# A change to a kernel

A Trainium2 kernel in raw Bass. Each change is traced through the code before it is run; then its result is given, and at the end why.

## The kernel

This version passes the check below. Parts that the changes do not touch are left out, as marked.

~~~python
# ... lines 1 to 6 stand in the diff
F16 = mybir.dt.float16
I32 = mybir.dt.int32
ALU = mybir.AluOpType
ACT = mybir.ActivationFunctionType
AX = mybir.AxisListType
EPS = 1e-5
# ... lines 13 to 15 left out
TS = 7
WIN = 10
WC = 3
RING = 4
F16_TOP = 2.0 ** 14
def pipeline(eng, slots, depth, unroll, stage):
# ... lines 22 to 30 left out
def build_gnn_ffn(nc, x, src, dst, gnn_w, gnn_b, gnn_gamma, gnn_beta, ffn_ln_w, ffn_ln_b, ffn_w, ffn_b, out):
    N, D = x.shape
    E = src.shape[0]
    L = gnn_w.shape[0]
    KC = D // P
    T = -(-N // P)
    LAST = N - (T - 1) * P
# ... lines 38 to 42 left out
    G = T // TS
# ... lines 44 to 49 left out
    KEYS = WIN * T
    root = ExitStack()
    with root:
        def sem(name):
            return root.enter_context(nc.semaphore(name))
        def sb(stack, name, shape, dt=F32):
            return stack.enter_context(nc.sbuf_tensor(name, shape, dt))
        def ps(stack, name, shape, dt=F32):
            return stack.enter_context(nc.psum_tensor(name, shape, dt))
        def dram(name, shape, dt):
            return nc.dram_tensor(name, shape, dt, kind="Internal").ap()
        def row(buf, t):
            return buf[:, bass.ds(t, 1), :].rearrange("p a d -> p (a d)")
        state = sb(root, "state", [P, T, D])
        mv = sb(root, "mv", [P, T, 2])
        rstd = sb(root, "rstd", [P, T])
        neg_half = sb(root, "neg_half", [P, T])
        eps_tile = sb(root, "eps_tile", [P, TS])
        ident = sb(root, "ident", [P, P])
# ... lines 69 to 76 left out
        count_tab = dram("count_tab", [T, P, T * P], F16)
        range_tab = dram("range_tab", [T, 2], F32)
        h_tab = dram("h_tab", [T * P, D], F32)
        gnn = root.enter_context(ExitStack())
        dinv = sb(gnn, "dinv", [P, T])
        degs = sb(gnn, "degs", [P, T])
        scale_up = sb(gnn, "scale_up", [P, L, T])
        scale_down = sb(gnn, "scale_down", [P, L, T])
# ... lines 85 to 87 left out
        iota_part = sb(gnn, "iota_part", [P, 1])
        ident_h = sb(gnn, "ident_h", [P, P], F16)
        ones_h = sb(gnn, "ones_h", [P, 1], F16)
        half_tile = sb(gnn, "half_tile", [P, 2, L])
# ... lines 92 to 97 stand in the diff
        part_done, key_done, minmax_done, tabs_stored = sem("part_done"), sem("key_done"), sem("minmax_done"), sem("tabs_stored")
        stat_done, base_made = sem("stat_done"), sem("base_made")
        thr_loaded, most_loaded, find, idx_made, rows_got, start_stored, start_loaded = (
            sem(s) for s in ("thr_loaded", "most_loaded", "find", "idx_made", "rows_got", "start_stored", "start_loaded"))
        bound, bound_pe, bound_pool = sem("bound"), sem("bound_pe"), sem("bound_pool")
        starts = sb(gnn, "starts", [1, W_ALL], I32)
        with ExitStack() as ph:
# ... lines 105 to 114 left out
            with nc.Block() as block:
# ... lines 116 to 146 left out
                def _(act):
                    for i in range(L):
                        act.dma_start(w_gnn[:, i, :, :],
                                      gnn_w[i, :, :].rearrange("(k p) d -> p k d", p=P)).then_inc(params_loaded, 16)
# ... lines 151 to 157 stand in the diff
                    g.iota(w_base[:, :], [[WIN, WPT]], base=0, channel_multiplier=P,
                           allow_small_or_imprecise_dtypes=True).then_inc(base_made, 1)
                    g.iota(iota_row[:, :], [[1, P]], base=0, channel_multiplier=0, allow_small_or_imprecise_dtypes=True)
                    g.iota(iota_h[:, :], [[1, KEYS]], base=0, channel_multiplier=0, allow_small_or_imprecise_dtypes=True)
# ... lines 162 to 169 left out
                    g.affine_select(out=ident[:, :], in_=ident[:, :], compare_op=ALU.not_equal, fill=1.0,
                                    base=0, pattern=[[-1, P]], channel_multiplier=1).then_inc(const_set, 1)
# ... lines 172 to 224 left out
                def _(pool):
                    pool.wait_ge(idx_made, 1)
                    for g in range(WG):
                        nc.gpsimd.indirect_dma_start(got[:, g, :], None, dst_tab[:, :],
                                                     bass.IndirectOffsetOnAxis(idx[:, g:g + 1], 0)).then_inc(rows_got, 16)
                    pool.wait_ge(bound, 3 * L + 2)
                    nc.gpsimd.tensor_tensor(norm[:, :, :], norm[:, :, :], half_tile[:, :, :], ALU.pow).then_inc(bound_pool, 1)
                @block.tensor
                def _(pe):
                    pe.wait_ge(bound, L)
                    nc.tensor.matmul(wsum_ps[:, :], ones_f[:, :], wsum[:, :], start=True, stop=True).then_inc(bound_pe, 1)
# ... lines 236 to 304 left out
                def is_tile(t):
                    return not isinstance(t, int) or 0 <= t < T
                def late(t, n):
                    return not isinstance(t, int) or t >= n
# ... lines 309 to 400 left out
                def _(dve):
                    nc.vector.tensor_reduce(part_sum[:, :], degs[:, :], AX.X, ALU.add).then_inc(total_made, 1)
                    dve.wait_ge(total_done, 1)
                    nc.vector.tensor_scalar(flag[:, :], total_ps[0:1, :], float(E), None, ALU.is_equal).then_inc(flag_made, 1)
                @block.tensor
                def _(pe):
                    pe.wait_ge(total_made, 1)
                    nc.tensor.matmul(total_ps[:, :], ones_f[:, :], part_sum[:, :], start=True, stop=True).then_inc(total_done, 1)
        def counted(eng):
            return eng.value_load(flag[0:1, 0:1], min_val=0, max_val=1)
        h_stack = gnn.enter_context(ExitStack())
        h_split = sb(h_stack, "h_split", [P, T, 2 * D], F16)
        strips = sb(h_stack, "strips", [P, RING, T * P], F16)
# ... lines 414 to 517 left out
                def _(pool):
                    with pool.If(counted(pool) == 0):
                        nc.gpsimd.iota(kup, [[1, CH]], base=1, channel_multiplier=0,
                                       allow_small_or_imprecise_dtypes=True)
                        nc.gpsimd.iota(kdown, [[-1, CH]], base=CH, channel_multiplier=0,
                                       allow_small_or_imprecise_dtypes=True).then_inc(kdown_set, 1)
# ... lines 524 to 552 left out
        with nc.Block() as block:
            @block.vector
            def _(dve):
                nc.vector.tensor_scalar(degs[:, :], degs[:, :], 1.0, None, ALU.add).then_inc(deg1_made, 1)
                dve.wait_ge(dinv_made, 1)
                for i in range(L):
                    nc.vector.tensor_scalar(scale_up[:, i, :], dinv[:, :], sigma[:, i, 0:1], None, ALU.mult)
                    nc.vector.tensor_scalar(scale_down[:, i, :], dinv[:, :], sigma[:, i, 1:2], None, ALU.mult)
            @block.gpsimd
            def _(pool):
# ... lines 563 to 589 stand in the diff
            v.tensor_scalar(xr, row(state, t), mv[:, tt, 0:1].rearrange("p a c -> p (a c)"), rstd[:, tt],
                            ALU.subtract, ALU.mult).then_inc(dch, 1)
            if i > 0:
                dve.wait_ge(dch, base + 1)
                v.tensor_tensor(xr, xr, rows3[:, i - 1, 1, :], ALU.mult).then_inc(dch, 1)
                dve.wait_ge(dch, base + 2)
# ... lines 596 to 604 stand in the diff
            bd = 0 if i == 0 else T + (i - 1) * T * per
            with ExitStack() as ph:
                xr = sb(ph, f"{nm}_xr", [P, 2, D])
                xt = sb(ph, f"{nm}_xt", [P, 2, KC, P])
                xt_ps = ps(ph, f"{nm}_xt_ps", [P, 2, 512])
                h_ps = ps(ph, f"{nm}_h_ps", [P, 2, 512])
                with nc.Block() as block:
                    def is_tile(t):
                        return not isinstance(t, int) or 0 <= t < T
                    def late(t, n):
# ... lines 615 to 689 stand in the diff
                def steps(eng, body, tail=None):
                    with eng.Fori(0, T) as t:
                        s0 = entry(eng, t, 0, 0, T * CH)
                        n = entry(eng, t, 1, 1, CH)
                        k0 = entry(eng, t, 2, 0, CH - 1)
                        with eng.Fori(0, n) as j:
                            body(t, s0 + j, k0 + j)
                        if tail:
                            tail(t)
# ... lines 699 to 766 stand in the diff
                            dve.wait_ge(whole_made, T)
                            dve.wait_ge(h_stored, 16 * T)
                            dve.sem_inc(free, 1)
# ... lines 770 to 789 left out
                    def _(pool):
                        with pool.If(counted(pool) == 0):
                            pool.wait_ge(h_stored, 16 * T)
                            def body(t, s, k):
                                kk = nc.s_assert_within(k, 0, CH - 1)
                                pool.wait_ge(free, s + 1)
                                nc.gpsimd.tensor_copy(idx[:, :], src_col[:, bass.ds(kk, 1)]).then_inc(idx_ready, 1)
                                pool.wait_ge(idx_ready, s + 1)
                                pool.sem_inc(idx_seen, 1)
                                nc.gpsimd.indirect_dma_start(rows[:, :], None, h_tab[:, :],
# ... lines 800 to 844 stand in the diff
        fw_sum = sem("fw_sum")
        with ExitStack() as ph:
            w_nat = sb(ph, "w_nat", [P, KC, D])
# ... lines 848 to 859 left out
                def _(sp):
                    sp.dma_start(w_nat[:, :, :], ffn_w.rearrange("(k p) c -> p k c", p=P)).then_inc(fw_loaded, 16)
                    sp.dma_start(fb[:, :], ffn_b.partition_broadcast(P)).then_inc(fw_loaded, 16)
                    with nc.allow_non_contiguous_dma(reason="two vectors onto partitions"):
                        sp.dma_start(lnw[:, :], ffn_ln_w.rearrange("(k p) -> p k", p=P)).then_inc(fw_loaded, 16)
                        sp.dma_start(lnb[:, :], ffn_ln_b.rearrange("(k p) -> p k", p=P)).then_inc(fw_loaded, 16)
# ... lines 866 to 896 left out
        SLOTS = 4
        BANKS = -(-TS // 2)
        Z_LAG, TURN_LAG, VAR_LAG, PE_LAG, H_LAG = 0, 4, 3, 1, 5
# ... lines 900 to 903 left out
        with ExitStack() as ph:
            h2 = sb(ph, "h2", [P, SLOTS, TS, D])
# ... lines 906 to 918 left out
            def late(s, n):
                return not isinstance(s, int) or s >= n
            with nc.Block() as block:
                @block.scalar
                def _(act):
                    def turn_out(s, u, j):
# ... lines 925 to 928 left out
                        nc.scalar.activation(zt[:, u, 4 * j:4 * j + 2 * tiles(j), :].rearrange("p a b -> p (a b)"),
                                             zt_ps[j][:, 0:n], ACT.Copy).then_inc(zt_copied, 1)
                    def stage(k, u):
                        if on(k):
                            if late(k, G):
                                act.wait_ge(h_done, (k - G + 1) * BANKS)
# ... lines 935 to 941 stand in the diff
                                turn_out(s, (u - TURN_LAG) % 2, j)
                        s = k - 2
                        if on(s):
                            act.wait_ge(h2_done, s + 1)
# ... lines 946 to 956 left out
                def _(dve):
                    v = nc.vector
                    def stage(k, u):
                        s = k - 1
                        if on(s):
# ... lines 962 to 968 stand in the diff
                            for j in range(BANKS):
                                dve.wait_ge(prod_done, s * BANKS + j + 1)
# ... lines 971 to 977 stand in the diff
                        s = k - VAR_LAG
                        if on(s):
                            dve.wait_ge(z_done, s + 1)
                            for i in range(TS):
                                last = v.bn_stats(zst[:, i, :], z[:, (u - VAR_LAG) % SLOTS, i, :])
# ... lines 983 to 1009 left out
                def _(pe):
# ... lines 1011 to 1018 left out
                    def multiply(s, u, j):
# ... lines 1020 to 1022 left out
                        for a in range(tiles(j)):
                            for c in range(KC):
                                last = nc.tensor.matmul(h_ps[j][:, a * D:(a + 1) * D], zt[:, u, 4 * j + 2 * a + c, :],
                                                        w_scan[:, c, :], start=c == 0, stop=c == KC - 1)
                        last.then_inc(prod_done, 1)
                    def stage(k, u):
# ... lines 1029 to 1036 left out
        out_made = sem("out_made")
        out_stored = sem("out_stored")
        with nc.Block() as block:
            @block.vector
# ... lines 1041 to 1055 stand in the diff
def kernel(**inputs):
    import numpy as _np
    import concourse.bacc as _bacc
# ... lines 1059 to 1071 left out
~~~

## The check

Each version is built for the chip and then run in the instruction-level simulator with its race detector on. The run must end, and the outputs must be finite and agree with the reference within bounds. A version can fail by a data race, a semaphore race, a deadlock, NaN or inf, wrong values, a read of memory that it has not written, or a refusal by the build. The simulator fills memory that was never written with NaN and refuses most reads of bytes that still belong to an earlier tile.

## Change 1, to the kernel above

~~~diff
--- before.py
+++ after.py
@@ -1,6 +1,6 @@
 import concourse.bass as bass
 from concourse import mybir
-from contextlib import ExitStack
+from contextlib import ExitStack, nullcontext
 P = 128
 F32 = mybir.dt.float32
 BF16 = mybir.dt.bfloat16
@@ -92,6 +92,7 @@
         ones_f = sb(gnn, "ones_f", [P, P])
         stats6 = sb(gnn, "stats6", [P, T, 6])
         w_gnn = sb(gnn, "w_gnn", [P, L, KC, D])
+        cols2 = sb(gnn, "cols2", [P, L, 2, KC])
         rows3 = sb(gnn, "rows3", [P, L, 3, D])
         x_loaded, edges_loaded, params_loaded = sem("x_loaded"), sem("edges_loaded"), sem("params_loaded")
         pad_set, const_set = sem("pad_set"), sem("const_set")
@@ -151,7 +152,11 @@
                         for j, v in enumerate((gnn_b, gnn_gamma, gnn_beta)):
                             act.dma_start(rows3[:, i, j, :],
                                           v[i:i + 1, :].partition_broadcast(P)).then_inc(params_loaded, 16)
-                    act.wait_ge(params_loaded, 16 * 4 * L)
+                        with nc.allow_non_contiguous_dma(reason="two vectors onto partitions"):
+                            for j, v in enumerate((gnn_gamma, gnn_beta)):
+                                act.dma_start(cols2[:, i, j, :],
+                                              v[i, :].rearrange("(k p) -> p k", p=P)).then_inc(params_loaded, 16)
+                    act.wait_ge(params_loaded, 16 * 6 * L)
                 @block.gpsimd
                 def _(pool):
                     g = nc.gpsimd
@@ -563,27 +568,31 @@
                 pool.wait_ge(deg1_made, 1)
                 nc.gpsimd.tensor_tensor(dinv[:, :], degs[:, :], neg_half[:, :], ALU.pow).then_inc(dinv_made, 1)
         stat_steps, rstd_ready = sem("stat_steps"), sem("rstd_ready")
-        def rstd_of_rows(name, turn):
+        def only(eng, always):
+            return nullcontext() if always else eng.If(counted(eng) == 0)
+        def rstd_of_rows(name, turn, always=True):
             small, base = stat_steps, 7 * turn
             with ExitStack() as ph:
                 half = sb(ph, f"{name}_half", [P, T])
                 with nc.Block() as block:
                     @block.vector
                     def _(dve):
-                        v = nc.vector
-                        v.tensor_tensor(mv[:, :, 0], stats6[:, :, 1], stats6[:, :, 4], ALU.add).then_inc(small, 1)
-                        v.tensor_tensor(half[:, :], stats6[:, :, 1], stats6[:, :, 4], ALU.subtract).then_inc(small, 1)
-                        v.tensor_tensor(mv[:, :, 1], stats6[:, :, 2], stats6[:, :, 5], ALU.add).then_inc(small, 1)
-                        dve.wait_ge(small, base + 3)
-                        v.tensor_scalar(mv[:, :, 0], mv[:, :, 0], 0.5, None, ALU.mult).then_inc(small, 1)
-                        v.scalar_tensor_tensor(half[:, :], half[:, :], 0.25, half[:, :], ALU.mult, ALU.mult).then_inc(small, 1)
-                        v.tensor_scalar(mv[:, :, 1], mv[:, :, 1], 1.0 / D, EPS, ALU.mult, ALU.add).then_inc(small, 1)
-                        dve.wait_ge(small, base + 6)
-                        v.tensor_tensor(mv[:, :, 1], mv[:, :, 1], half[:, :], ALU.add).then_inc(small, 1)
+                        with only(dve, always):
+                            v = nc.vector
+                            v.tensor_tensor(mv[:, :, 0], stats6[:, :, 1], stats6[:, :, 4], ALU.add).then_inc(small, 1)
+                            v.tensor_tensor(half[:, :], stats6[:, :, 1], stats6[:, :, 4], ALU.subtract).then_inc(small, 1)
+                            v.tensor_tensor(mv[:, :, 1], stats6[:, :, 2], stats6[:, :, 5], ALU.add).then_inc(small, 1)
+                            dve.wait_ge(small, base + 3)
+                            v.tensor_scalar(mv[:, :, 0], mv[:, :, 0], 0.5, None, ALU.mult).then_inc(small, 1)
+                            v.scalar_tensor_tensor(half[:, :], half[:, :], 0.25, half[:, :], ALU.mult, ALU.mult).then_inc(small, 1)
+                            v.tensor_scalar(mv[:, :, 1], mv[:, :, 1], 1.0 / D, EPS, ALU.mult, ALU.add).then_inc(small, 1)
+                            dve.wait_ge(small, base + 6)
+                            v.tensor_tensor(mv[:, :, 1], mv[:, :, 1], half[:, :], ALU.add).then_inc(small, 1)
                     @block.gpsimd
                     def _(pool):
-                        pool.wait_ge(small, base + 7)
-                        nc.gpsimd.tensor_tensor(rstd[:, :], mv[:, :, 1], neg_half[:, :], ALU.pow).then_inc(rstd_ready, 1)
+                        with only(pool, always):
+                            pool.wait_ge(small, base + 7)
+                            nc.gpsimd.tensor_tensor(rstd[:, :], mv[:, :, 1], neg_half[:, :], ALU.pow).then_inc(rstd_ready, 1)
         def layer_input(dve, i, t, xr, dch, base):
             v = nc.vector
             tt = bass.ds(t, 1)
@@ -596,9 +605,10 @@
                 v.tensor_tensor(xr, xr, rows3[:, i - 1, 2, :], ALU.add).then_inc(dch, 1)
                 dve.wait_ge(dch, base + 3)
                 v.tensor_scalar(xr, xr, 0.0, None, ALU.max).then_inc(dch, 1)
+        xr_made, y_made = sem("xr_made"), sem("y_made")
         x_made, x_turned, xt_copied, prod, hi_made, lo_made, dch = (
             sem(s) for s in ("x_made", "x_turned", "xt_copied", "prod", "hi_made", "lo_made", "input_steps"))
-        def layer_product(i):
+        def layer_product(i, always=True):
             nm = f"l{i}p"
             per = 1 if i == 0 else 4
             b = i * T
@@ -615,75 +625,251 @@
                         return not isinstance(t, int) or t >= n
                     @block.vector
                     def _(dve):
-                        def stage(k, u):
-                            if is_tile(k):
-                                if late(k, 2):
-                                    dve.wait_ge(x_turned, b + k - 1)
-                                layer_input(dve, i, k, xr[:, u, :], dch, bd + k * per)
-                                dve.wait_ge(dch, bd + (k + 1) * per)
-                                dve.sem_inc(x_made, 1)
-                            t = k - 2
-                            if is_tile(t) and late(k, 2):
-                                dve.wait_ge(hi_made, b + t + 1)
-                                nc.vector.scalar_tensor_tensor(row(h_split, t)[:, D:2 * D], h_ps[:, u, 0:D],
-                                                               scale_up[:, i, bass.ds(t, 1)], row(h_split, t)[:, 0:D],
-                                                               ALU.mult, ALU.subtract).then_inc(lo_made, 1)
-                        pipeline(dve, T, 2, 2, stage)
+                        with only(dve, always):
+                            def stage(k, u):
+                                if is_tile(k):
+                                    if late(k, 2):
+                                        dve.wait_ge(x_turned, b + k - 1)
+                                    layer_input(dve, i, k, xr[:, u, :], dch, bd + k * per)
+                                    dve.wait_ge(dch, bd + (k + 1) * per)
+                                    dve.sem_inc(x_made, 1)
+                                t = k - 2
+                                if is_tile(t) and late(k, 2):
+                                    dve.wait_ge(hi_made, b + t + 1)
+                                    nc.vector.scalar_tensor_tensor(row(h_split, t)[:, D:2 * D], h_ps[:, u, 0:D],
+                                                                   scale_up[:, i, bass.ds(t, 1)], row(h_split, t)[:, 0:D],
+                                                                   ALU.mult, ALU.subtract).then_inc(lo_made, 1)
+                            pipeline(dve, T, 2, 2, stage)
                     @block.tensor
                     def _(pe):
-                        def stage(k, u):
-                            if is_tile(k):
-                                pe.wait_ge(x_made, b + k + 1)
-                                if late(k, 2):
-                                    pe.wait_ge(xt_copied, b + k - 1)
-                                for c in range(KC):
-                                    last = nc.tensor.transpose(xt_ps[:, u, c * P:(c + 1) * P],
-                                                               xr[:, u, c * P:(c + 1) * P], ident[:, :])
-                                last.then_inc(x_turned, 1)
-                            t = k - 1
-                            if is_tile(t):
-                                pe.wait_ge(xt_copied, b + t + 1)
-                                if late(k, 4):
-                                    pe.wait_ge(lo_made, b + t - 1)
-                                for c in range(KC):
-                                    last = nc.tensor.matmul(h_ps[:, 1 - u, 0:D], xt[:, 1 - u, c, :], w_gnn[:, i, c, :],
-                                                            start=c == 0, stop=c == KC - 1)
-                                last.then_inc(prod, 1)
-                        pipeline(pe, T, 4, 2, stage)
+                        with only(pe, always):
+                            def stage(k, u):
+                                if is_tile(k):
+                                    pe.wait_ge(x_made, b + k + 1)
+                                    if late(k, 2):
+                                        pe.wait_ge(xt_copied, b + k - 1)
+                                    for c in range(KC):
+                                        last = nc.tensor.transpose(xt_ps[:, u, c * P:(c + 1) * P],
+                                                                   xr[:, u, c * P:(c + 1) * P], ident[:, :])
+                                    last.then_inc(x_turned, 1)
+                                t = k - 1
+                                if is_tile(t):
+                                    pe.wait_ge(xt_copied, b + t + 1)
+                                    if late(k, 4):
+                                        pe.wait_ge(lo_made, b + t - 1)
+                                    for c in range(KC):
+                                        last = nc.tensor.matmul(h_ps[:, 1 - u, 0:D], xt[:, 1 - u, c, :], w_gnn[:, i, c, :],
+                                                                start=c == 0, stop=c == KC - 1)
+                                    last.then_inc(prod, 1)
+                            pipeline(pe, T, 4, 2, stage)
                     @block.scalar
                     def _(act):
-                        def stage(k, u):
-                            if is_tile(k):
-                                act.wait_ge(x_turned, b + k + 1)
-                                if late(k, 2):
-                                    act.wait_ge(prod, b + k - 1)
-                                nc.scalar.activation(xt[:, u, :, :].rearrange("p c n -> p (c n)"), xt_ps[:, u, 0:D],
-                                                     ACT.Copy).then_inc(xt_copied, 1)
-                            t = k - 1
-                            if is_tile(t):
-                                act.wait_ge(prod, b + t + 1)
-                                nc.scalar.activation(row(h_split, t)[:, 0:D], h_ps[:, 1 - u, 0:D], ACT.Copy,
-                                                     scale=scale_up[:, i, bass.ds(t, 1)]).then_inc(hi_made, 1)
-                        pipeline(act, T, 2, 2, stage)
+                        with only(act, always):
+                            def stage(k, u):
+                                if is_tile(k):
+                                    act.wait_ge(x_turned, b + k + 1)
+                                    if late(k, 2):
+                                        act.wait_ge(prod, b + k - 1)
+                                    nc.scalar.activation(xt[:, u, :, :].rearrange("p c n -> p (c n)"), xt_ps[:, u, 0:D],
+                                                         ACT.Copy).then_inc(xt_copied, 1)
+                                t = k - 1
+                                if is_tile(t):
+                                    act.wait_ge(prod, b + t + 1)
+                                    nc.scalar.activation(row(h_split, t)[:, 0:D], h_ps[:, 1 - u, 0:D], ACT.Copy,
+                                                         scale=scale_up[:, i, bass.ds(t, 1)]).then_inc(hi_made, 1)
+                            pipeline(act, T, 2, 2, stage)
+        def await_slot(eng, s, i, t, n):
+            if not isinstance(t, int) or t >= n:
+                eng.wait_ge(s, i * T + t - n + 1)
+            elif i > 0:
+                eng.wait_ge(s, i * T - (T - 1 - t) % n)
+        def counted_layers():
+            h_ab = (h_split[:, :, :], state[:, :, :].bitcast(F16))
+            c_loaded = [sem(f"c_loaded{r}") for r in range(RING)]
+            strip_done, low_out, both, biased, seen, stat_ch, tile_rstd = (
+                sem(s) for s in ("strip_done", "low_out", "both", "biased", "seen", "stat_ch", "tile_rstd"))
+            x_in_loaded = [sem(f"x_in_loaded{u}") for u in range(2)]
+            y_ch = sem("y_ch")
+            loads = [len(range(r, T, RING)) for r in range(RING)]
+            DEPTH = 4
+            with ExitStack() as ph:
+                low = sb(ph, "low", [P, 2, D])
+                total = sb(ph, "total", [P, 2, D])
+                xr = sb(ph, "xr", [P, 2, D])
+                xt = sb(ph, "xt", [P, 2, KC, P])
+                x_in = sb(ph, "x_in", [P, 2, D])
+                tiny = sb(ph, "tiny", [P, 4])
+                acc = [ps(ph, f"acc{r}", [P, 512]) for r in range(RING)]
+                xt_ps = ps(ph, "xt_ps", [P, 2, 512])
+                h_ps = ps(ph, "h_ps_l", [P, 2, 512])
+                def is_tile(t):
+                    return not isinstance(t, int) or 0 <= t < T
+                def stat(t, c):
+                    return stats6[:, bass.ds(t, 1), c:c + 1].rearrange("p a c -> p (a c)")
+                def mean(t):
+                    return mv[:, bass.ds(t, 1), 0:1].rearrange("p a c -> p (a c)")
+                def variance(t):
+                    return mv[:, bass.ds(t, 1), 1:2].rearrange("p a c -> p (a c)")
+                with nc.Block() as block:
+                    @block.sync
+                    def _(sp):
+                        with sp.If(counted(sp) == 1):
+                            for i in range(L):
+                                def stage(t, r):
+                                    if is_tile(t):
+                                        await_slot(sp, strip_done, i, t, RING)
+                                        sp.dma_start(strips[:, r, :],
+                                                     count_tab[bass.ds(t, 1), :, :].rearrange("a p m -> p (a m)"))\
+                                          .then_inc(c_loaded[r], 16)
+                                pipeline(sp, T, RING, RING, stage)
+                    @block.tensor
+                    def _(pe):
+                        with pe.If(counted(pe) == 1):
+                            for i in range(L):
+                                h_in = h_ab[i % 2]
+                                def stage(k, r):
+                                    if is_tile(k):
+                                        pe.wait_ge(c_loaded[r], i * loads[r] * 16 + (k - r) * (16 // RING) + 16)
+                                        await_slot(pe, both, i, k, RING)
+                                        nc.tensor.matmul(acc[r][:, :], ident_h[:, :], row(h_in, k), start=True, stop=False)
+                                        for s in range(T):
+                                            last = nc.tensor.matmul(acc[r][:, :], strips[:, r, s * P:(s + 1) * P],
+                                                                    h_in[:, s, :], start=False, stop=s == T - 1)
+                                        last.then_inc(strip_done, 1)
+                                    if i == L - 1:
+                                        return
+                                    t, u, n = k - 1, (r - 1) % 2, i + 1
+                                    if is_tile(t):
+                                        pe.wait_ge(xr_made, i * T + t + 1)
+                                        await_slot(pe, xt_copied, n, t, 2)
+                                        for c in range(KC):
+                                            last = nc.tensor.transpose(xt_ps[:, u, c * P:(c + 1) * P],
+                                                                       xr[:, u, c * P:(c + 1) * P], ident[:, :])
+                                        last.then_inc(x_turned, 1)
+                                    t, u = k - 2, r % 2
+                                    if is_tile(t):
+                                        pe.wait_ge(xt_copied, n * T + t + 1)
+                                        await_slot(pe, lo_made, n, t, 2)
+                                        for c in range(KC):
+                                            last = nc.tensor.matmul(h_ps[:, u, 0:D], xt[:, u, c, :], w_gnn[:, n, c, :],
+                                                                    start=c == 0, stop=c == KC - 1)
+                                        last.then_inc(prod, 1)
+                                pipeline(pe, T, DEPTH, RING, stage)
+                                if i < L - 1:
+                                    pe.wait_ge(hi_made, (i + 2) * T)
+                                    pe.wait_ge(lo_made, (i + 2) * T)
+                    @block.scalar
+                    def _(act):
+                        with act.If(counted(act) == 1):
+                            for i in range(L):
+                                h_out = h_ab[(i + 1) % 2]
+                                def stage(k, r):
+                                    if i == L - 1 and is_tile(k):
+                                        if not isinstance(k, int) or k >= 2:
+                                            act.wait_ge(y_ch, 4 * (k - 1))
+                                        if isinstance(k, int) and k == T - 1:
+                                            act.dma_start(x_in[0:LAST, r % 2, :], x[(T - 1) * P:N, :])\
+                                               .then_inc(x_in_loaded[r % 2], 16)
+                                        else:
+                                            act.dma_start(x_in[:, r % 2, :], x[bass.ds(k * P, P), :])\
+                                               .then_inc(x_in_loaded[r % 2], 16)
+                                    if is_tile(k):
+                                        act.wait_ge(strip_done, i * T + k + 1)
+                                        await_slot(act, both, i, k, 2)
+                                        nc.scalar.activation(low[:, r % 2, :], acc[r][:, D:2 * D], ACT.Copy).then_inc(low_out, 1)
+                                    if i == L - 1:
+                                        return
+                                    t, u, n = k - 1, (r - 1) % 2, i + 1
+                                    if is_tile(t):
+                                        act.wait_ge(x_turned, n * T + t + 1)
+                                        await_slot(act, prod, n, t, 2)
+                                        for c in range(KC):
+                                            last = nc.scalar.activation(xt[:, u, c, :], xt_ps[:, u, c * P:(c + 1) * P],
+                                                                        ACT.Relu, scale=cols2[:, i, 0, c:c + 1],
+                                                                        bias=cols2[:, i, 1, c:c + 1])
+                                        last.then_inc(xt_copied, 1)
+                                    t, u = k - 2, r % 2
+                                    if is_tile(t):
+                                        act.wait_ge(prod, n * T + t + 1)
+                                        nc.scalar.activation(row(h_out, t)[:, 0:D], h_ps[:, u, 0:D], ACT.Copy,
+                                                             scale=scale_up[:, n, bass.ds(t, 1)]).then_inc(hi_made, 1)
+                                pipeline(act, T, DEPTH, RING, stage)
+                    @block.vector
+                    def _(dve):
+                        v = nc.vector
+                        def statistics(base, t):
+                            dve.wait_ge(stat_ch, base + 1)
+                            v.tensor_tensor(tiny[:, 0:1], stat(t, 1), stat(t, 4), ALU.subtract).then_inc(stat_ch, 1)
+                            v.scalar_tensor_tensor(tiny[:, 1:2], stat(t, 2), D * EPS, stat(t, 5), ALU.add, ALU.add)\
+                             .then_inc(stat_ch, 1)
+                            dve.wait_ge(stat_ch, base + 3)
+                            v.scalar_tensor_tensor(mean(t), tiny[:, 0:1], -0.5, stat(t, 1), ALU.mult, ALU.add)\
+                             .then_inc(stat_ch, 1)
+                            v.scalar_tensor_tensor(tiny[:, 2:3], tiny[:, 0:1], 0.25, tiny[:, 0:1], ALU.mult, ALU.mult)\
+                             .then_inc(stat_ch, 1)
+                            dve.wait_ge(stat_ch, base + 5)
+                            v.scalar_tensor_tensor(variance(t), tiny[:, 1:2], 1.0 / D, tiny[:, 2:3], ALU.mult, ALU.add)\
+                             .then_inc(stat_ch, 1)
+                        with dve.If(counted(dve) == 1):
+                            for i in range(L):
+                                h_out = h_ab[(i + 1) % 2]
+                                def stage(k, r):
+                                    u = r % 2
+                                    if is_tile(k):
+                                        g = i * T + k
+                                        dve.wait_ge(low_out, g + 1)
+                                        v.tensor_tensor(total[:, u, :], acc[r][:, 0:D], low[:, u, :], ALU.add).then_inc(both, 1)
+                                        dve.wait_ge(both, g + 1)
+                                        v.scalar_tensor_tensor(total[:, u, :], total[:, u, :], scale_down[:, i, bass.ds(k, 1)],
+                                                               rows3[:, i, 0, :], ALU.mult, ALU.add).then_inc(biased, 1)
+                                        dve.wait_ge(biased, g + 1)
+                                        dve.sem_inc(seen, 1)
+                                        v.bn_stats(row(stats6, k), total[:, u, :]).then_inc(stat_ch, 1)
+                                        statistics(g * 6, k)
+                                        dve.wait_ge(tile_rstd, g + 1)
+                                        if i < L - 1:
+                                            await_slot(dve, x_turned, i + 1, k, 2)
+                                        v.tensor_scalar(xr[:, u, :], total[:, u, :], mean(k), rstd[:, bass.ds(k, 1)],
+                                                        ALU.subtract, ALU.mult).then_inc(xr_made, 1)
+                                        if i == L - 1:
+                                            dve.wait_ge(xr_made, g + 1)
+                                            v.tensor_tensor(xr[:, u, :], xr[:, u, :], rows3[:, i, 1, :], ALU.mult).then_inc(y_ch, 1)
+                                            dve.wait_ge(y_ch, 4 * k + 1)
+                                            v.tensor_tensor(xr[:, u, :], xr[:, u, :], rows3[:, i, 2, :], ALU.add).then_inc(y_ch, 1)
+                                            dve.wait_ge(y_ch, 4 * k + 2)
+                                            dve.wait_ge(x_in_loaded[u], (k - u) * 8 + 16)
+                                            v.scalar_tensor_tensor(row(state, k), xr[:, u, :], 0.0, x_in[:, u, :],
+                                                                   ALU.max, ALU.add).then_inc(y_ch, 1)
+                                            dve.wait_ge(y_ch, 4 * k + 3)
+                                            dve.sem_inc(y_ch, 1)
+                                            v.bn_stats(row(stats6, k), row(state, k))
+                                    t, n = k - 2, i + 1
+                                    if i < L - 1 and is_tile(t):
+                                        dve.wait_ge(hi_made, n * T + t + 1)
+                                        v.scalar_tensor_tensor(row(h_out, t)[:, D:2 * D], h_ps[:, u, 0:D],
+                                                               scale_up[:, n, bass.ds(t, 1)], row(h_out, t)[:, 0:D],
+                                                               ALU.mult, ALU.subtract).then_inc(lo_made, 1)
+                                pipeline(dve, T, DEPTH, RING, stage)
+                    @block.gpsimd
+                    def _(pool):
+                        with pool.If(counted(pool) == 1):
+                            for i in range(L):
+                                def stage(t, r):
+                                    if is_tile(t):
+                                        pool.wait_ge(stat_ch, (i * T + t + 1) * 6)
+                                        nc.gpsimd.tensor_tensor(rstd[:, bass.ds(t, 1)], variance(t), neg_half[:, 0:1],
+                                                                ALU.pow).then_inc(tile_rstd, 1)
+                                pipeline(pool, T, DEPTH, RING, stage)
         def layer_sum(i):
             nm = f"l{i}s"
-            c_loaded = [sem(f"{nm}_c_loaded{r}") for r in range(RING)]
-            strip_done, low_out, both, biased, seen = (sem(f"{nm}_{s}") for s in ("strip_done", "low_out", "both", "biased", "seen"))
             whole_made, h_stored, idx_ready, idx_seen, rows_ready, hot_ready, summed, free, iota_set, g_biased = (
                 sem(f"{nm}_{s}") for s in ("whole", "h_stored", "idx", "idx_seen", "rows", "hot", "summed", "free", "iota", "g_biased"))
             with ExitStack() as ph:
-                low = sb(ph, f"{nm}_low", [P, 2, D])
-                total = sb(ph, f"{nm}_total", [P, 2, D])
                 idx = sb(ph, f"{nm}_idx", [P, 1], I32)
                 rows = sb(ph, f"{nm}_rows", [P, D])
                 hot = sb(ph, f"{nm}_hot", [P, P])
                 tile_iota = sb(ph, f"{nm}_iota_t", [P, P])
-                acc = [ps(ph, f"{nm}_acc{r}", [P, 512]) for r in range(RING)]
                 sum_ps = ps(ph, f"{nm}_ps", [P, D])
-                def is_tile(t):
-                    return not isinstance(t, int) or 0 <= t < T
-                def late(t, n):
-                    return not isinstance(t, int) or t >= n
                 def entry(eng, t, c, least, most):
                     return eng.value_load(tab[0:1, bass.ds(t, 1), c:c + 1].rearrange("p a b -> p (a b)"),
                                           min_val=least, max_val=most)
@@ -699,68 +885,23 @@
                 with nc.Block() as block:
                     @block.sync
                     def _(sp):
-                        with sp.If(counted(sp) == 1):
-                            def stage(t, r):
-                                if is_tile(t):
-                                    if late(t, RING):
-                                        sp.wait_ge(strip_done, t - RING + 1)
-                                    sp.dma_start(strips[:, r, :],
-                                                 count_tab[bass.ds(t, 1), :, :].rearrange("a p m -> p (a m)"))\
-                                      .then_inc(c_loaded[r], 16)
-                            pipeline(sp, T, RING, RING, stage)
-                        with sp.Else():
+                        with sp.If(counted(sp) == 0):
                             with sp.Fori(0, T) as t:
                                 sp.wait_ge(whole_made, t + 1)
                                 sp.dma_start(h_tab[bass.ds(t * P, P), :], row(state, t)).then_inc(h_stored, 16)
                     @block.tensor
                     def _(pe):
-                        with pe.If(counted(pe) == 1):
-                            def stage(t, r):
-                                if is_tile(t):
-                                    pe.wait_ge(c_loaded[r], (t - r) * (16 // RING) + 16)
-                                    if late(t, RING):
-                                        pe.wait_ge(both, t - RING + 1)
-                                    nc.tensor.matmul(acc[r][:, :], ident_h[:, :], row(h_split, t), start=True, stop=False)
-                                    for s in range(T):
-                                        last = nc.tensor.matmul(acc[r][:, :], strips[:, r, s * P:(s + 1) * P],
-                                                                h_split[:, s, :], start=False, stop=s == T - 1)
-                                    last.then_inc(strip_done, 1)
-                            pipeline(pe, T, RING, RING, stage)
-                        with pe.Else():
+                        with pe.If(counted(pe) == 0):
                             def body(t, s, k):
                                 pe.wait_ge(rows_ready, (s + 1) * 16)
                                 pe.wait_ge(hot_ready, s + 1)
                                 pe.wait_ge(free, s + 1)
                                 nc.tensor.matmul(sum_ps[:, :], hot[:, :], rows[:, :], start=True, stop=True).then_inc(summed, 1)
                             steps(pe, body)
-                    @block.scalar
-                    def _(act):
-                        with act.If(counted(act) == 1):
-                            def stage(t, r):
-                                if is_tile(t):
-                                    act.wait_ge(strip_done, t + 1)
-                                    if late(t, 2):
-                                        act.wait_ge(both, t - 1)
-                                    nc.scalar.activation(low[:, r % 2, :], acc[r][:, D:2 * D], ACT.Copy).then_inc(low_out, 1)
-                            pipeline(act, T, RING, RING, stage)
                     @block.vector
                     def _(dve):
                         v = nc.vector
-                        with dve.If(counted(dve) == 1):
-                            def stage(t, r):
-                                if is_tile(t):
-                                    dve.wait_ge(low_out, t + 1)
-                                    if late(t, 2):
-                                        dve.wait_ge(biased, t - 1)
-                                    v.tensor_tensor(total[:, r % 2, :], acc[r][:, 0:D], low[:, r % 2, :], ALU.add).then_inc(both, 1)
-                                    dve.wait_ge(both, t + 1)
-                                    v.scalar_tensor_tensor(row(state, t), total[:, r % 2, :], scale_down[:, i, bass.ds(t, 1)],
-                                                           rows3[:, i, 0, :], ALU.mult, ALU.add).then_inc(biased, 1)
-                                    dve.wait_ge(biased, t + 1)
-                                    dve.sem_inc(seen, 1)
-                                    v.bn_stats(row(stats6, t), row(state, t))
-                            pipeline(dve, T, RING, RING, stage)
-                        with dve.Else():
+                        with dve.If(counted(dve) == 0):
                             with dve.Fori(0, T) as t:
                                 v.tensor_tensor(row(state, t), row(h_split, t)[:, 0:D], row(h_split, t)[:, D:2 * D],
                                                 ALU.add).then_inc(whole_made, 1)
@@ -800,45 +941,50 @@
                                                              bass.IndirectOffsetOnAxis(idx[:, 0:1], 0)).then_inc(rows_ready, 16)
                             steps(pool, body)
         rstd_of_rows("x", 0)
+        layer_product(0)
+        counted_layers()
         for i in range(L):
-            layer_product(i)
+            if i > 0:
+                layer_product(i, False)
             layer_sum(i)
-            rstd_of_rows(f"l{i}", i + 1)
-        h_stack.close()
-        resid = sb(root, "resid", [P, T, D])
-        w_scan = sb(root, "w_scan", [P, KC, D])
-        b_scan = sb(root, "b_scan", [P, D])
-        fin, x_again, x_zero, y_made = sem("fin"), sem("x_again"), sem("x_zero"), sem("y_made")
+            rstd_of_rows(f"l{i}", i + 1, False)
+        fin, x_again, x_zero = sem("fin"), sem("x_again"), sem("x_zero")
         with ExitStack() as ph:
+            x_tile = sb(ph, "x_tile", [P, D])
             xr = sb(ph, "fin_x", [P, D])
             with nc.Block() as block:
                 @block.sync
                 def _(sp):
-                    sp.wait_ge(x_zero, 1)
-                    for g in range(G):
-                        full = min((g + 1) * TS, T - 1)
-                        sp.dma_start(resid[:, g * TS:full, :],
-                                     x[g * TS * P:full * P, :].rearrange("(t p) d -> p t d", p=P)).then_inc(x_again, 16)
-                    sp.dma_start(resid[0:LAST, T - 1, :], x[(T - 1) * P:N, :]).then_inc(x_again, 16)
+                    with sp.If(counted(sp) == 0):
+                        with sp.Fori(0, T - 1) as t:
+                            sp.wait_ge(x_zero, t + 1)
+                            sp.dma_start(x_tile[:, :], x[bass.ds(t * P, P), :]).then_inc(x_again, 16)
+                        sp.wait_ge(x_zero, T)
+                        sp.dma_start(x_tile[0:LAST, :], x[(T - 1) * P:N, :]).then_inc(x_again, 16)
                 @block.vector
                 def _(dve):
-                    nc.vector.memset(resid[:, T - 1, :], 0.0).then_inc(x_zero, 1)
-                    dve.wait_ge(x_again, 16 * (G + 1))
-                    with dve.Fori(0, T) as t:
-                        layer_input(dve, L, t, xr[:, :], fin, t * 5)
-                        dve.wait_ge(fin, t * 5 + 4)
-                        nc.vector.tensor_tensor(row(resid, t), row(resid, t), xr[:, :], ALU.add).then_inc(fin, 1)
-                        dve.wait_ge(fin, t * 5 + 5)
-                        dve.sem_inc(y_made, 1)
-                        nc.vector.bn_stats(row(stats6, t), row(resid, t))
+                    with dve.If(counted(dve) == 0):
+                        nc.vector.memset(x_tile[:, :], 0.0).then_inc(x_zero, 1)
+                        with dve.Fori(0, T) as t:
+                            layer_input(dve, L, t, xr[:, :], fin, t * 4)
+                            dve.wait_ge(fin, t * 4 + 4)
+                            dve.wait_ge(x_again, (t + 1) * 16)
+                            nc.vector.tensor_tensor(row(state, t), x_tile[:, :], xr[:, :], ALU.add).then_inc(x_zero, 1)
+                            dve.wait_ge(x_zero, t + 2)
+                            dve.sem_inc(y_made, 1)
+                            nc.vector.bn_stats(row(stats6, t), row(state, t))
         rstd_of_rows("y", L + 1)
+        h_stack.close()
+        resid = state
+        scan_h = sb(root, "scan_h", [P, T, D])
+        w_scan = sb(root, "w_scan", [P, KC, D])
+        b_scan = sb(root, "b_scan", [P, D])
         with nc.Block() as block:
             @block.vector
             def _(dve):
-                with dve.Fori(0, T) as t:
-                    tt = bass.ds(t, 1)
-                    nc.vector.tensor_scalar(row(state, t), row(resid, t), mv[:, tt, 0:1].rearrange("p a c -> p (a c)"),
-                                            rstd[:, tt], ALU.subtract, ALU.mult)
+                for t in range(T):
+                    nc.vector.tensor_scalar(scan_h[:, t, :], resid[:, t, :], mv[:, t, 0:1], rstd[:, t:t + 1],
+                                            ALU.subtract, ALU.mult)
         fw_loaded = sem("fw_loaded")
         fw_turned = sem("fw_turned")
         fw_dve = sem("fw_dve")
@@ -935,7 +1081,7 @@
                             if late(k, SLOTS):
                                 act.wait_ge(z_done, k - SLOTS + 1)
                             g = k % G
-                            nc.scalar.activation(h2[:, u, :, :], state[:, bass.ds(g * TS, TS), :], ACT.Tanh).then_inc(tanh_done, 1)
+                            nc.scalar.activation(h2[:, u, :, :], scan_h[:, bass.ds(g * TS, TS), :], ACT.Tanh).then_inc(tanh_done, 1)
                         s = k - TURN_LAG
                         if on(s):
                             for j in range(BANKS // 2):
@@ -962,7 +1108,7 @@
                             dve.wait_ge(tanh_done, s + 1)
                             w = (u - 1) % SLOTS
                             v.scalar_tensor_tensor(h2[:, w, :, :], h2[:, w, :, :], RES_SCALE,
-                                                   state[:, bass.ds((s % G) * TS, TS), :], ALU.mult, ALU.add).then_inc(h2_done, 1)
+                                                   scan_h[:, bass.ds((s % G) * TS, TS), :], ALU.mult, ALU.add).then_inc(h2_done, 1)
                         s = k - H_LAG
                         if on(s):
                             dve.wait_ge(rstd_done, s + 1)
@@ -971,7 +1117,7 @@
                                 for a in range(tiles(j)):
                                     i = 2 * j + a
                                     last = v.scalar_tensor_tensor(
-                                        state[:, bass.ds((s % G) * TS + i, 1), :].rearrange("p a d -> p (a d)"),
+                                        scan_h[:, bass.ds((s % G) * TS + i, 1), :].rearrange("p a d -> p (a d)"),
                                         h_ps[j][:, a * D:(a + 1) * D], zrs[:, (u - H_LAG) % SLOTS, i:i + 1], b_scan[:, :],
                                         ALU.mult, ALU.add)
                                 last.then_inc(h_done, 1)
@@ -1041,15 +1187,15 @@
             def _(dve):
                 for g in range(G):
                     a = slice(g * TS, (g + 1) * TS)
-                    nc.vector.tensor_tensor(state[:, a, :], state[:, a, :], resid[:, a, :], ALU.add).then_inc(out_made, 1)
+                    nc.vector.tensor_tensor(scan_h[:, a, :], scan_h[:, a, :], resid[:, a, :], ALU.add).then_inc(out_made, 1)
             @block.sync
             def _(sp):
                 for g in range(G):
                     sp.wait_ge(out_made, g + 1)
                     full = min((g + 1) * TS, T - 1)
                     sp.dma_start(out[g * TS * P:full * P, :].rearrange("(t p) d -> p t d", p=P),
-                                 state[:, g * TS:full, :]).then_inc(out_stored, 16)
-                sp.dma_start(out[(T - 1) * P:N, :], state[0:LAST, T - 1, :]).then_inc(out_stored, 16)
+                                 scan_h[:, g * TS:full, :]).then_inc(out_stored, 16)
+                sp.dma_start(out[(T - 1) * P:N, :], scan_h[0:LAST, T - 1, :]).then_inc(out_stored, 16)
                 sp.wait_ge(out_stored, 16 * (G + 1))
 _INS = ["x", "src", "dst", "L0_gnn_W", "L0_gnn_b", "L0_gnn_gamma", "L0_gnn_beta",
         "L0_ffn_ln_w", "L0_ffn_ln_b", "L0_ffn_W", "L0_ffn_b"]
~~~

### Trace

1. The hunks in order.
 - Import of `nullcontext`.
 - `cols2` [P, L, 2, KC] is added, with two more small DMAs per layer, and the wait becomes `16 * 6 * L`.
 - `only` and an `always` flag are added. `rstd_of_rows` (`stats6`, `mv`, `rstd`, `stat_steps`, `rstd_ready`) and `layer_product` can now be skipped by a runtime If.
 - `xr_made` and `y_made` are declared early.
 - `await_slot` and `counted_layers` are added: `low`, `total`, `xr`, `xt`, `x_in`, `tiny`, eight PSUM banks and many semaphores, with `state` bitcast to F16 as a second h buffer.
 - `layer_sum` keeps only its flag 0 branch.
 - The call sequence changes: layers 1 and up and the per-layer rstd are called with `False`.
 - The final residual moves into `state`, and its whole block runs only on flag 0.
 - `scan_h` replaces `state` in the scan and the output.

2. Parameter loads. Per layer there are one weight, three row and two column DMAs, six in all at 16 each, which matches `16 * 6 * L`. `cols2[:, i, j, :]` receives `v[i, :].rearrange("(k p) -> p k", p=P)`, so partition p, column c holds feature c*128+p. After the transpose, partition p of block c is that feature. `scale=cols2[:, i, 0, c:c + 1]` and the bias therefore apply gamma and beta correctly, and Relu follows. The Trainium skill's ScalarE page gives `func(scale * in + bias)` with per-partition pointers, so the operands are legal.

3. PSUM. `acc` takes four banks, and `xt_ps` and `h_ps` at [P, 2, 512] fp32 take two each: 4 + 2 + 2 = 8, the whole memory. The allocation fits if no earlier PSUM tensor is open. The scope of `total_ps` is left out, so nothing is charged here.

4. Strip ring. In layer i, tile t uses slot t % 4. For t = 0 and i = 1, `await_slot` waits for `T - (T-1) % 4`, the count after the last layer 0 tile in slot 0. A middle t = 9 waits for `T + 6`, tile 5 complete. On PE, the loaded target for t = 9, r = 1 is `loads[1]*16 + 8*4/... `; written properly, `(9 - 1) * (16 // 4) + 16 = 48`, three loads of slot 1 in this layer. The last tile follows the same formula. The ring closes.

5. Can the tile pipeline block at k = 2? PE runs strip 2, then transposes tile 1 after `xr_made`, then multiplies tile 0. DVE tile 2 needs `low_out` 2, which needs only strip 2, and it needs `x_turned` of tile 0, issued at PE stage 1. ACT copies `low` before it waits for `x_turned`. At a layer's end PE waits for `hi_made` and `lo_made` at `(i + 2) * T`: `layer_product(0)` supplied T and each counted layer adds T. No cycle appears.

6. Statistics chain. `bn_stats` gives 1, then 2, 2 and 1: six per tile, and `statistics(g * 6, k)` waits for base+1, +3 and +5. Pool waits for `(i * T + t + 1) * 6`, then raises `tile_rstd`, which DVE awaits at `g + 1`. The variance is (a + b + D·EPS)/D plus a quarter of the squared mean difference. The mean is `stat1 - 0.5*(stat1 - stat4)`. Both agree with the older formulas.

7. Last layer. `y_ch` rises by 1 + 1 + 1 + 1 = 4 per tile. ACT refills `x_in` at k = 2 after `y_ch >= 4`, when tile 0 is complete. DVE waits for `(k - u) * 8 + 16`, 32 at k = 2 and k = 3: two loads in each slot. These counts close.

8. Does the last layer write `state` while PE reads it? It writes `row(state, k)`, while `h_in = h_ab[i % 2]`. For odd L the input of layer L-1 is `h_split` and there is no overlap. For even L the input would be `state`, and early tiles would be overwritten before later strips read them. L comes from `gnn_w.shape[0]`, and lines 38 to 42 are left out. This stays open and is not needed if a later step settles the verdict.

9. Semaphores that survive from skipped code. `rstd_of_rows` uses `small, base = stat_steps, 7 * turn`. All its increments are inside `with only(dve, always)`. The calls are `rstd_of_rows("x", 0)`, then `rstd_of_rows(f"l{i}", i + 1, False)` for each layer, then `rstd_of_rows("y", L + 1)` with `always` true. With flag 0, each turn adds 7 and turn L+1 starts at `7 * (L + 1)`. With flag 1, what value does the last call meet?

10. By hand with flag 1. Turn 0 runs: 3 + 3 + 1 increments, `stat_steps = 7`. `counted_layers` increments `stat_ch`, a different semaphore, created by `sem(s)` inside it; no line of it touches `stat_steps`. Turns 1 to L are under `eng.If(counted(eng) == 0)`, so DVE skips all seven increments and the value stays 7. In turn L+1 DVE issues three operations, bringing it to 10. Then it executes `dve.wait_ge(small, base + 3)` with base = `7 * (L + 1)`. The target is 17 for L = 1, 24 for L = 2 and 31 for L = 3. The remaining increments of that block follow this wait on the same engine. Pool waits for `base + 7` and increments only `rstd_ready`. No other printed producer exists, so the wait is never met.

11. Could flag 1 be avoided? The flag is `is_equal` of the total counted and `float(E)`, and the counted branch is what the whole change serves; it is the ordinary case when every edge lands in the windows. On a flag 0 input the final block agrees: `x_zero` is 1 after the memset and rises once per tile, `x_again` is waited for at `(t + 1) * 16`, `fin` counts 4 per tile, and `stat_steps` is exact.

12. Remaining hunks. `scan_h` is written for every t before the scan reads it, `resid = state` stays unchanged afterwards, and the output sums read both. `h_stack.close()` comes before the new root tensors. In the last tile, rows LAST and above of `x_in` hold an earlier tile's x, finite and never stored to `out`.

13. Weighing. The certain fault on the counted branch is the wait of turn L+1 on `stat_steps`: 10 available against at least 17. It holds on every schedule. The possible overlap of step 8 would come earlier, but only for an even L, which the printed lines do not show. The forecast is a hang in the "y" statistics block on an input that takes the counted branch.

Verdict before the run: it deadlocks (chance of passing: 4 in 100).

### Result

The version deadlocked.

~~~text
DeadlockException: Deadlock detected!
simulate(): machine quiescent with 10 timeline(s) still parked — deadlock:
  Core 0: DVE waits for an instruction of its own.
  The program has branches, so an instruction said to be still to come may never run.
  Core 0: DVE is stuck at I-10501 (TensorScalarPtr, kernel.py:586): stat_steps (Sem150) is 10 and must be >= 31. DVE I-10501 (TensorScalarPtr, kernel.py:586) would add 1, but DVE is stuck at it; 3 more instructions would add to it.
  Core 0: SP is stuck at I-10519 (EventSemaphore): barrier_Pool_Activation_PE_DVE_SP_release (Sem97) is 0 and must be >= 1. PL I-10522 (EventSemaphore) would add 4, but comes 4 instructions after I-10509, where PL is stuck; 4 more instructions would add to it.
  Core 0: ACT is stuck at I-10513 (EventSemaphore): barrier_Pool_Activation_PE_DVE_SP_release (Sem97) is 0 and must be >= 1. PL I-10522 (EventSemaphore) would add 4, but comes 4 instructions after I-10509, where PL is stuck; 4 more instructions would add to it.
  Core 0: PL is stuck at I-10509 (TensorTensor, kernel.py:595): stat_steps (Sem150) is 10 and m
~~~

## Trying a fix

Steps 9 and 10 found this fault: the message's `stat_steps` 10 against 31 is 7 + 3 against `7 * (L + 1) + 3` with L = 3. Skippable turns need their own semaphore, so that the "y" call starts at 7 for either flag.

~~~diff
--- before.py
+++ after.py
@@ -568,9 +568,9 @@
                 pool.wait_ge(deg1_made, 1)
                 nc.gpsimd.tensor_tensor(dinv[:, :], degs[:, :], neg_half[:, :], ALU.pow).then_inc(dinv_made, 1)
-        stat_steps, rstd_ready = sem("stat_steps"), sem("rstd_ready")
+        stat_steps, layer_steps, rstd_ready = sem("stat_steps"), sem("layer_steps"), sem("rstd_ready")
         def only(eng, always):
             return nullcontext() if always else eng.If(counted(eng) == 0)
         def rstd_of_rows(name, turn, always=True):
-            small, base = stat_steps, 7 * turn
+            small, base = stat_steps if always else layer_steps, 7 * turn
             with ExitStack() as ph:
                 half = sb(ph, f"{name}_half", [P, T])
@@ -948,5 +948,5 @@
                 layer_product(i, False)
             layer_sum(i)
-            rstd_of_rows(f"l{i}", i + 1, False)
+            rstd_of_rows(f"l{i}", i, False)
         fin, x_again, x_zero = sem("fin"), sem("x_again"), sem("x_zero")
         with ExitStack() as ph:
@@ -974,5 +974,5 @@
                             dve.sem_inc(y_made, 1)
                             nc.vector.bn_stats(row(stats6, t), row(state, t))
-        rstd_of_rows("y", L + 1)
+        rstd_of_rows("y", 1)
         h_stack.close()
         resid = state
~~~

`stat_steps` now takes 7 from "x" and 7 from "y" under either flag, while `layer_steps` takes 7 per layer only on flag 0, from base 0. One more semaphore is needed. With L = 3 the last layer reads `h_split`, so step 8's overlap is absent. The scan on `scan_h` has not run yet and could hide a second fault, but its printed lines are consistent. Chance of passing: 88 in 100.

The patched version passed the check.

The pass confirms that the "y" call's waits on `stat_steps` are met and that the scan on `scan_h` gives right values; the patched version was not run on a chip. It cures the fault at the price of one semaphore, with no added order and no part of the change given up. A semaphore of their own is one cure and not the only one: raising `stat_steps` by the skipped 7 * L on flag 1 would also meet the old targets (not run). The result does not say that a flag 0 input was run, so the `layer_steps` counts rest on the code.

## Why change 1 failed

A wait with a target fixed at build time needs its increments on every runtime path that reaches it. The rule comes from the code, and the runs bear it out. Before the change the layer calls of `rstd_of_rows` were unconditional, so each turn found the seven increments of every turn before it. A chip on the same branch would hang too, since nothing else raises the semaphore (not run).

The trace in hindsight. The forecast was right, and steps 9 and 10 decided it. One clause of step 5 is too wide: in the last counted layer ACT returns at `if i == L - 1:` and DVE skips what stands under `if i < L - 1 and is_tile(t):`, so that layer adds nothing to `hi_made` or `lo_made`. No wait needs those counts, since PE's wait stands under `if i < L - 1:`, so the conclusion of the step holds. The same step says that `low_out` of tile 2 needs only strip 2. ACT also waits there for `both` of tile 0, and at its stage 1, earlier in its order, for `x_turned` of tile 0. Both come from earlier stages, so no cycle follows. In step 4 the target 48 counts only the loads of the current layer; for i = 1 the code waits for `loads[1]` * 16 + 48, which still closes. The result settles step 8: L = 3 is odd, so the last layer's input is `h_split` and writing `state` there overwrites no matmul input; the patched version keeps that code and passes. It also settles step 11's doubt about the branch, since the failing run skipped turns 1 to 3. Step 3 left earlier PSUM scopes open because lines were left out; the build went through, so the banks fit. The flag 0 counts of step 11 were not run by the failing case.

To carry over. When calls that share a running semaphore become conditional at runtime, recount the value on each branch before every later wait that the branch can reach and whose target is fixed at build time.
